# A change to a kernel

A Trainium2 kernel in raw Bass. Each change is traced through the code before it is run; then its result is given, and at the end why.

## The inputs

The reference program's inputs, by name, type and shape:

~~~text
x: float32 [8192, 64]
adj: float32 [8192, 8192]
L0_gnn_weight: float32 [64, 64]
L1_gnn_W1: float32 [64, 64]
L1_gnn_wih1: float32 [192, 64]
L1_gnn_whh1: float32 [192, 64]
L1_gnn_bih1: float32 [192]
L1_gnn_bhh1: float32 [192]
L1_gnn_W2: float32 [64, 64]
L1_gnn_wih2: float32 [192, 64]
L1_gnn_whh2: float32 [192, 64]
L1_gnn_bih2: float32 [192]
L1_gnn_bhh2: float32 [192]
~~~

## The kernel

This version passes the check below.

~~~python
import numpy as np
import concourse.bass as bass
from concourse import mybir
from concourse.alu_op_type import AluOpType as ALU
from contextlib import ExitStack
N, C = 8192, 64
P = 128
B = 512
NB = N // B
KT = B // P
BATCH = 4
BATCHES = NB // BATCH
RAW = 4
UNITS = 2
UW = KT * B // UNITS
SPL = 4
EPS = 1e-5
G = 4 * C
E1_TURNS = {"take": 2, "project": 1, "norm": 4, "root": 5, "h": 6, "turn": 5, "turned": 8, "y": 7, "y_halves": 10}
E1_LAST = {"take": 2, "project": 1, "norm": 3, "root": 4, "h": 4, "turn": 3, "turned": 5, "y": 4, "y_halves": 6}
G_TURNS = [
    {"old": 0, "take": 2, "sums": 1, "sigmoid": 3, "tanh": 4, "turn": 3, "turned": 5, "y": 4, "y_halves": 6},
    {"old": 0, "take": 2, "sums": 1, "sigmoid": 4, "tanh": 5, "turn": 4, "turned": 6, "y": 5, "y_halves": 7},
    {"old": 0, "take": 2, "sums": 1, "sigmoid": 4, "tanh": 5, "turn": 5, "turned": 7, "y": 6, "y_halves": 9},
]
Y1_TURNS = {"mean": -5, "square": -3, "var": -2, "root": -1, "h": -1, "hi": 0}
SPAN = 5
DEFER = (14, 13, 12)
DIAGONAL = {15: 5, 14: 4, 13: 2, 12: 1}
SPARE = (0.2, 1.6)
KEEP = 5
def mixed(some, others):
    at = [(i / len(some), 1, x) for i, x in enumerate(some)] + [(i / len(others), 0, x) for i, x in enumerate(others)]
    return [x for _, _, x in sorted(at, key=lambda y: y[:2])]
def plan():
    visits = []
    def visit(sweep, row, blocks):
        t0 = visits[-1][2] + len(visits[-1][3]) if visits else 0
        uses = [(product, own, r if not own else row) for r, _, todo in blocks for product, own in todo]
        done = 0
        marked = []
        for r, k, todo in blocks:
            marks = []
            for product, own in todo:
                use = uses[done]
                marks.append((product, own, use not in uses[:done], use not in uses[done + 1:]))
                done += 1
            marked.append((r, k, marks))
        blocks = marked
        begin = t0 + len(blocks)
        if visits:
            begin = max(begin, visits[-1][4] + SPAN)
        visits.append((sweep, row, t0, blocks, begin))
    visit(1, 0, [(0, k, [(1, True)]) for k in range(NB - 1, -1, -1)])
    for row in range(1, NB):
        two = [(row, k, [(1, True), (2, True)]) for k in range(row - 1)]
        one = [(row, k, [(1, True)]) for k in range(row, NB)]
        visit(1, row, (mixed(two, one) if two else one) + [(row, row - 1, [(1, True), (2, True)])])
    left = [list(range(row + 1 + (row in DEFER))) for row in range(NB)]
    diagonals = iter(range(NB - 1 - len(DIAGONAL), -1, -1))
    for row in range(NB - 1, -1, -1):
        aside = [(r, r, [(2, False)]) for _, r in zip(range(DIAGONAL.get(row, 0)), diagonals)]
        spare = round(SPARE[0] * (NB - 1 - row) + SPARE[1]) if row not in DIAGONAL else 4
        while spare > 0:
            known = [[k for k in left[r] if k >= row + 2] for r in range(NB)]
            sizes = [(min(len(known[r]), len(left[r]) - KEEP, spare, 4), len(left[r]), r) for r in range(NB)]
            sizes = [x for x in sizes if x[0] > 0 and (x[2], 3) not in [(r, p) for r, _, ((p, _),) in aside]]
            if not sizes:
                break
            size, _, r = max(sizes, key=lambda x: (x[0] if row in DIAGONAL else 0, x[1]))
            for k in known[r][-size:]:
                aside.append((r, k, [(3, False)]))
                left[r].remove(k)
            spare -= size
        own = [(row, k, [(2, True)] + [(3, True)] * (k not in left[row])) for k in range(NB - 1, row, -1)]
        diagonal = [(row, row, [(2, True)])] if row in DIAGONAL else []
        if row == NB - 1:
            visit(2, row, aside + diagonal)
        else:
            last = own[-1:] if row not in DEFER else diagonal
            rest = own[:-1] if row not in DEFER else own
            others = aside + (diagonal if row not in DEFER else [])
            visit(2, row, (mixed(rest, others) if rest else others) + last)
    long = sorted((r for r in range(NB) if len(left[r]) >= KEEP), key=lambda r: -len(left[r]))
    short = [r for r in range(NB) if len(left[r]) < KEEP]
    order = []
    while long or short:
        order += long[:1] + short[:1]
        long, short = long[1:], short[1:]
    for row in order:
        visit(3, row, [(row, k, [(3, True)]) for k in reversed(left[row])])
    return visits, visits[-1][2] + len(visits[-1][3])
def has_p3(row):
    return row < NB - 1 and not (row == NB - 2 and row in DEFER)
def asides(visits):
    found = []
    for _, _, t0, blocks, _ in visits:
        for t, (row, _, todo) in enumerate(blocks, t0):
            for product, own, _, closes in todo:
                if not own and closes:
                    found.append((t, len(found), row, product))
    return found
def build(nc, blocks, x, w0, w1, w2, wi1, wi2, wh1, wh2, ident_in, out):
    f32, f32r = mybir.dt.float32, mybir.dt.float32r
    ACT = mybir.ActivationFunctionType
    AX = mybir.AxisListType
    ctx = ExitStack()
    with ctx:
        def sb(name, shape, dt=f32):
            return ctx.enter_context(nc.sbuf_tensor(name, shape, dt))
        def pb(name, shape):
            return ctx.enter_context(nc.psum_tensor(name, shape, f32))
        def sem(name):
            return ctx.enter_context(nc.semaphore(name))
        ya = sb("ya", [P, NB, KT, 2 * C], f32r)
        yb = sb("yb", [P, NB, KT, 2 * C], f32r)
        part = sb("part", [P, NB, B])
        x1 = sb("x1", [P, NB, KT, C])
        hall = sb("hall", [P, NB, KT, C])
        raw = sb("raw", [P, RAW, UNITS, UW])
        hi = sb("hi", [P, SPL, UW], f32r)
        lo = sb("lo", [P, SPL, UW], f32r)
        w0s = sb("w0s", [P, C])
        w1s = sb("w1s", [C, C])
        w2s = sb("w2s", [C, C])
        wi = [sb("wi1s", [P, 3 * C]), sb("wi2s", [P, 3 * C])]
        wh = [sb("wh1s", [C + 2, G]), sb("wh2s", [C + 2, G])]
        ident = sb("ident", [P, P])
        mt = sb("mt", [P, B])
        ht = sb("ht", [C + 2, B])
        hs = sb("hs", [P, KT, C])
        dev = sb("dev", [P, KT, C])
        sq = sb("sq", [P, KT, C])
        st = sb("st", [P, 5, KT])
        rz = sb("rz", [P, KT, 2 * C])
        acc_a = pb("acc_a", [P, 2, B])
        acc_b = pb("acc_b", [P, 2, B])
        ps_g = pb("ps_g", [P, KT, G])
        ps_t = ps_g[:, :B // G, :].rearrange("p a b -> p (a b)")
        acc_c = pb("acc_c", [P, B])
        ps_y = pb("ps_y", [P, KT, P])
        ACC3 = [acc_b[:, 0, :], acc_a[:, 1, :], acc_b[:, 1, :], acc_a[:, 0, :]]
        ROWS = BATCH * KT
        def rows_of(buf, b):
            first = BATCH * (BATCHES - 1 - b)
            return buf[:, first:first + BATCH, :, :].rearrange("p a k c -> p (a k) c")
        def scratch(b, i):
            first = BATCH * (BATCHES - 1 - b) + i * BATCH // 2
            return part[:, first:first + BATCH // 2, :].rearrange("p a (k c) -> p (a k) c", c=C)
        def stat(b, i):
            return rz[:, b, i * ROWS:(i + 1) * ROWS]
        def spread(per_row):
            return per_row.unsqueeze(2).to_broadcast([P, ROWS, C])
        loaded = [sem(f"loaded{s}") for s in range(RAW)]
        hi_ready = sem("hi_ready")
        lo_ready = sem("lo_ready")
        used = sem("used")
        consts_in = sem("consts_in")
        x_in = [sem("x_in_right"), sem("x_in_rest")]
        ones_set = sem("ones_set")
        y1_mean = sem("y1_mean")
        y1_dev = sem("y1_dev")
        y1_sq = sem("y1_sq")
        y1_step = sem("y1_step")
        ln_step = sem("ln_step")
        var_ready = sem("var_ready")
        std_ready = sem("std_ready")
        h_ready = sem("h_ready")
        y1_hi = sem("y1_hi")
        y1_ready = sem("y1_ready")
        e1_mt = sem("e1_mt")
        e1_part = sem("e1_part")
        e1_agg = sem("e1_agg")
        e1_x1 = sem("e1_x1")
        e1_t = sem("e1_t")
        e1_ht = sem("e1_ht")
        e1_kept = sem("e1_kept")
        e1_y = sem("e1_y")
        e1_yhi = sem("e1_yhi")
        y2_ready = sem("y2_ready")
        g_old = sem("g_old")
        g_oldt = sem("g_oldt")
        g_oldht = sem("g_oldht")
        g_mt = sem("g_mt")
        g_part = sem("g_part")
        g_gates = sem("g_gates")
        g_rz = sem("g_rz")
        g_step = sem("g_step")
        g_narg = sem("g_narg")
        g_n = sem("g_n")
        g_h = sem("g_h")
        g_t = sem("g_t")
        g_ht = sem("g_ht")
        g_kept = sem("g_kept")
        g_y = sem("g_y")
        g_yhi = sem("g_yhi")
        y3_ready = sem("y3_ready")
        aside_part = sem("aside_part")
        stored = sem("stored")
        past_pool = sem("past_pool")
        block = ctx.enter_context(nc.Block())
        VISITS, T_END = plan()
        T_DONE = VISITS[-1][4] + 6
        def rows(sweep):
            found = [x for x in VISITS if x[0] == sweep]
            return [(row, o, t0, blocks_) for o, (_, row, t0, blocks_, _) in enumerate(found)]
        def ending(t):
            for v, (sweep, row, t0, blocks_, begin) in enumerate(VISITS):
                if begin <= t <= begin + 12:
                    if sweep == 1:
                        turn = E1_TURNS if row < NB - 1 else E1_LAST
                    else:
                        following = len(VISITS[v + 1][3]) if v + 1 < len(VISITS) else 0
                        turn = G_TURNS[(following >= 7) + (following >= 12)] if sweep == 2 else G_TURNS[1]
                    yield sweep, row, v % NB, t0 + len(blocks_), turn, t - begin
        @block.sync
        def _(sp):
            def load(row, k, t):
                sp.wait_ge(lo_ready, UNITS * (t + 1))
                sp.dma_start(raw[:, t % RAW, :, :].rearrange("p u w -> p (u w)"), blocks[row, k, :, :])\
                    .then_inc(loaded[t % RAW], 16)
            for _, _, t0, blocks_, _ in VISITS:
                for t, (row, k, _) in enumerate(blocks_, t0):
                    if t == RAW:
                        for dst, src in ((w0s[:C, :], w0), (w0s[C:, :], w0), (w1s[:, :], w1), (w2s[:, :], w2),
                                         (wi[0][:C, :], wi1), (wi[0][C:, :], wi1), (wi[1][:C, :], wi2),
                                         (wi[1][C:, :], wi2), (wh[0][:, :], wh1), (wh[1][:, :], wh2),
                                         (ident[:, :], ident_in)):
                            sp.dma_start(dst, src).then_inc(consts_in, 16)
                    load(row, k, t)
            sp.wait_ge(stored, 16 * NB)
        @block.scalar
        def _(act):
            act.dma_start(x1[:, NB - BATCH:, :, :], x[:, NB - BATCH:, :, :]).then_inc(x_in[0], 16)
            act.dma_start(x1[:, :NB - BATCH, :, :], x[:, :NB - BATCH, :, :]).then_inc(x_in[1], 16)
            def split(t):
                act.wait_ge(loaded[t % RAW], 16 * (t // RAW + 1))
                for u in range(UNITS):
                    slot = (UNITS * t + u) % SPL
                    act.wait_ge(used, UNITS * t + u + 1)
                    nc.scalar.copy(hi[:, slot, :], raw[:, t % RAW, u, :]).then_inc(hi_ready, 1)
            def root(row):
                act.wait_ge(var_ready, BATCHES + row + 1)
                nc.scalar.activation(st[:, 3, :], st[:, 2, :], ACT.Sqrt).then_inc(std_ready, 1)
            def transposed(src_sem, n, dst_sem):
                act.wait_ge(src_sem, n)
                nc.scalar.copy(ht[:C, :], ps_t[:C, :]).then_inc(dst_sem, 1)
            def y1_square(b):
                act.wait_ge(y1_dev, b + 1)
                nc.scalar.activation(scratch(b, 1), scratch(b, 0), ACT.Square).then_inc(y1_sq, 1)
            def y1_root(b):
                act.wait_ge(var_ready, b + 1)
                nc.scalar.activation(stat(b, 3), stat(b, 2), ACT.Sqrt).then_inc(std_ready, 1)
            def y1_hi_half(b):
                act.wait_ge(h_ready, b + 1)
                nc.scalar.copy(rows_of(ya, b)[:, :, :C], rows_of(hall, b)).then_inc(y1_hi, 1)
            def e1_part_save(row, end):
                act.wait_ge(used, UNITS * end + SPL)
                nc.scalar.copy(part[:, row, :], acc_b[:, row % 2, :]).then_inc(e1_part, 1)
            def e1_y_hi(row):
                act.wait_ge(e1_y, row + 1)
                nc.scalar.copy(yb[:, row, :, :C], ps_y[:, :, :C]).then_inc(e1_yhi, 1)
            def g_sig(e):
                act.wait_ge(g_gates, e + 1)
                nc.scalar.activation(rz[:, :, :], ps_g[:, :, :2 * C], ACT.Sigmoid).then_inc(g_rz, 1)
            def g_tanh(e):
                act.wait_ge(g_narg, e + 1)
                nc.scalar.activation(sq[:, :, :], sq[:, :, :], ACT.Tanh).then_inc(g_n, 1)
            def g_part_save(e, row):
                act.wait_ge(g_mt, e + 1)
                nc.scalar.copy(part[:, row, :], acc_a[:, row % 2, :]).then_inc(g_part, 1)
            def g_y_hi(e, row):
                act.wait_ge(g_y, e + 1)
                nc.scalar.copy(ya[:, row, :, :C], ps_y[:, :, :C]).then_inc(g_yhi, 1)
            y1_square(0)
            y1_root(0)
            y1_hi_half(0)
            for t in range(T_DONE):
                for b in range(1, BATCHES):
                    if t == BATCH * b + Y1_TURNS["square"]:
                        y1_square(b)
                    if t == BATCH * b + Y1_TURNS["root"]:
                        y1_root(b)
                    if t == BATCH * b + Y1_TURNS["hi"]:
                        y1_hi_half(b)
                for sweep, row, o, end, turn, at in ending(t):
                    if sweep == 1:
                        if at == turn["take"] and row > 0:
                            e1_part_save(row, end)
                        if at == turn["root"]:
                            root(row)
                        if at == turn["turned"]:
                            transposed(e1_t, row + 1, e1_ht)
                        if at == turn["y_halves"]:
                            e1_y_hi(row)
                    else:
                        e = o + NB * (sweep - 2)
                        if at == turn["take"]:
                            transposed(g_oldt, e + 1, g_oldht)
                            if sweep == 2 and has_p3(row):
                                g_part_save(e, row)
                        if at == turn["sigmoid"]:
                            g_sig(e)
                        if at == turn["tanh"]:
                            g_tanh(e)
                        if sweep == 2 and at == turn["turned"]:
                            transposed(g_t, e + 1, g_ht)
                        if sweep == 2 and at == turn["y_halves"]:
                            g_y_hi(e, row)
                if t < T_END:
                    split(t)
        @block.vector
        def _(dve):
            dve.sem_inc(lo_ready, UNITS * RAW)
            nc.vector.memset(ht[C:, :], 1.0).then_inc(ones_set, 1)
            def split(t):
                for u in range(UNITS):
                    slot = (UNITS * t + u) % SPL
                    dve.wait_ge(hi_ready, UNITS * t + u + 1)
                    nc.vector.tensor_tensor(lo[:, slot, :], raw[:, t % RAW, u, :], hi[:, slot, :].bitcast(f32),
                                            ALU.subtract).then_inc(lo_ready, 1)
            LN_STEPS = 6
            def ln_first(row):
                def step(i, ins):
                    ins.then_inc(ln_step, 1)
                    dve.wait_ge(ln_step, row * LN_STEPS + i)
                step(1, nc.vector.tensor_reduce(st[:, 0, :], x1[:, row, :, :], AX.X, ALU.add))
                step(2, nc.vector.tensor_scalar(st[:, 1, :], st[:, 0, :], -1.0 / C, None, ALU.mult))
                step(3, nc.vector.tensor_tensor(dev[:, :, :], x1[:, row, :, :],
                                                st[:, 1, :].unsqueeze(2).to_broadcast([P, KT, C]), ALU.add))
                step(4, nc.vector.tensor_tensor(sq[:, :, :], dev[:, :, :], dev[:, :, :], ALU.mult))
                step(5, nc.vector.tensor_reduce(st[:, 0, :], sq[:, :, :], AX.X, ALU.add))
                nc.vector.tensor_scalar(st[:, 2, :], st[:, 0, :], 1.0 / C, EPS, ALU.mult, ALU.add).then_inc(var_ready, 1)
            def ln_second(row):
                dve.wait_ge(std_ready, BATCHES + row + 1)
                nc.vector.reciprocal(st[:, 4, :], st[:, 3, :]).then_inc(ln_step, 1)
                dve.wait_ge(ln_step, row * LN_STEPS + 6)
                nc.vector.scalar_tensor_tensor(out=hs[:, :, :], in0=dev[:, :, :], scalar=0.0,
                                               in1=st[:, 4, :].unsqueeze(2).to_broadcast([P, KT, C]),
                                               op0=ALU.max, op1=ALU.mult).then_inc(h_ready, 1)
            def e1_take(row, end):
                dve.wait_ge(used, UNITS * end + SPL)
                nc.vector.tensor_copy(mt[:, :], acc_a[:, row % 2, :]).then_inc(e1_mt, 1)
                if row == 0:
                    nc.vector.memset(part[:, 0, :], 0.0).then_inc(e1_part, 1)
            def e1_norm(row):
                dve.wait_ge(e1_agg, row + 1)
                nc.vector.tensor_tensor(x1[:, row, :, :], x1[:, row, :, :], ps_y[:, :, :C], ALU.add)\
                    .then_inc(e1_x1, 1)
                dve.wait_ge(e1_x1, row + 1)
                ln_first(row)
            def e1_y_lo(row):
                dve.wait_ge(e1_kept, row + 1)
                dve.wait_ge(e1_yhi, row + 1)
                nc.vector.tensor_tensor(yb[:, row, :, C:], ps_y[:, :, :C], yb[:, row, :, :C].bitcast(f32),
                                        ALU.subtract).then_inc(y2_ready, 1)
            Y1_STEPS = 3
            def y1_do(b, i, ins):
                ins.then_inc(y1_step, 1)
                dve.wait_ge(y1_step, b * Y1_STEPS + i)
            def y1_means(b):
                y1_do(b, 1, nc.vector.tensor_reduce(stat(b, 0), rows_of(x1, b), AX.X, ALU.add))
                nc.vector.tensor_scalar(stat(b, 1), stat(b, 0), -1.0 / C, None, ALU.mult).then_inc(y1_mean, 1)
            def y1_var(b):
                dve.wait_ge(y1_sq, b + 1)
                y1_do(b, 2, nc.vector.tensor_reduce(stat(b, 0), scratch(b, 1), AX.X, ALU.add))
                nc.vector.tensor_scalar(stat(b, 2), stat(b, 0), 1.0 / C, EPS, ALU.mult, ALU.add).then_inc(var_ready, 1)
            def y1_h(b):
                dve.wait_ge(std_ready, b + 1)
                y1_do(b, 3, nc.vector.reciprocal(stat(b, 4), stat(b, 3)))
                nc.vector.scalar_tensor_tensor(out=rows_of(hall, b), in0=scratch(b, 0), scalar=0.0,
                                               in1=spread(stat(b, 4)), op0=ALU.max, op1=ALU.mult).then_inc(h_ready, 1)
            G_STEPS = 5
            def g_do(e, i, ins):
                ins.then_inc(g_step, 1)
                dve.wait_ge(g_step, e * G_STEPS + i)
            def g_take(e, row, end, acc, sums):
                dve.wait_ge(used, UNITS * end + SPL)
                if sums:
                    dve.wait_ge(aside_part, sums)
                nc.vector.tensor_tensor(mt[:, :], acc, part[:, row, :], ALU.add).then_inc(g_mt, 1)
                if e < NB and not has_p3(row):
                    dve.wait_ge(g_mt, e + 1)
                    nc.vector.memset(part[:, row, :], 0.0).then_inc(g_part, 1)
            def g_argument(e):
                dve.wait_ge(g_rz, e + 1)
                g_do(e, 1, nc.vector.tensor_tensor(sq[:, :, :], rz[:, :, :C], ps_g[:, :, 3 * C:], ALU.mult))
                nc.vector.tensor_tensor(sq[:, :, :], sq[:, :, :], ps_g[:, :, 2 * C:3 * C], ALU.add).then_inc(g_narg, 1)
            def g_state(e, row, last):
                def step(i, ins):
                    g_do(e, i, ins)
                dve.wait_ge(g_n, e + 1)
                step(2, nc.vector.tensor_tensor(dev[:, :, :], hs[:, :, :], sq[:, :, :], ALU.subtract))
                step(3, nc.vector.tensor_tensor(dev[:, :, :], dev[:, :, :], rz[:, :, C:], ALU.mult))
                step(4, nc.vector.tensor_tensor(dev[:, :, :], dev[:, :, :], sq[:, :, :], ALU.add))
                if last:
                    step(5, nc.vector.scalar_tensor_tensor(out=x1[:, row, :, :], in0=dev[:, :, :], scalar=0.0,
                                                           in1=x1[:, row, :, :], op0=ALU.max, op1=ALU.add))
                    dve.sem_inc(g_h, 1)
                else:
                    step(5, nc.vector.tensor_scalar(hs[:, :, :], dev[:, :, :], 0.0, None, ALU.max))
                    dve.sem_inc(g_h, 1)
            def take_aside(n, row, product, end):
                if product == 2:
                    dve.wait_ge(e1_part, row + 1)
                else:
                    dve.wait_ge(g_part, NB - row)
                if n:
                    dve.wait_ge(aside_part, n)
                dve.wait_ge(used, UNITS * end + SPL)
                nc.vector.tensor_tensor(part[:, row, :], acc_c[:, :], part[:, row, :], ALU.add).then_inc(aside_part, 1)
            def g_y_lo(e, row):
                dve.wait_ge(g_yhi, e + 1)
                nc.vector.tensor_tensor(ya[:, row, :, C:], ps_y[:, :, :C], ya[:, row, :, :C].bitcast(f32),
                                        ALU.subtract).then_inc(y3_ready, 1)
            closed = {t + 1: (n, row, product) for t, n, row, product in asides(VISITS)}
            sums_of = {(row, product): n + 1 for n, row, product in closed.values()}
            dve.wait_ge(x_in[0], 16)
            y1_means(0)
            dve.wait_ge(y1_mean, 1)
            nc.vector.tensor_tensor(scratch(0, 0), rows_of(x1, 0), spread(stat(0, 1)), ALU.add).then_inc(y1_dev, 1)
            y1_var(0)
            y1_h(0)
            for t in range(T_DONE):
                for b in range(1, BATCHES):
                    if t == max(0, BATCH * b + Y1_TURNS["mean"]):
                        if b == 1:
                            dve.wait_ge(x_in[1], 16)
                        y1_means(b)
                    if t == BATCH * b + Y1_TURNS["var"]:
                        y1_var(b)
                    if t == BATCH * b + Y1_TURNS["h"]:
                        y1_h(b)
                for sweep, row, o, end, turn, at in ending(t):
                    if sweep == 1:
                        if at == turn["take"]:
                            e1_take(row, end)
                        if at == turn["norm"]:
                            e1_norm(row)
                        if at == turn["h"]:
                            ln_second(row)
                        if at == turn["y_halves"]:
                            e1_y_lo(row)
                    else:
                        e = o + NB * (sweep - 2)
                        if at == turn["take"]:
                            acc = acc_b[:, (row + 1) % 2, :] if sweep == 2 else ACC3[o % 4]
                            g_take(e, row, end, acc, sums_of.get((row, sweep), 0))
                        if at == turn["sigmoid"]:
                            g_argument(e)
                        if at == turn["tanh"]:
                            g_state(e, row, sweep == 3)
                        if sweep == 2 and at == turn["y_halves"]:
                            g_y_lo(e, row)
                if t - 1 in closed:
                    take_aside(*closed[t - 1], t - 1)
                if t < T_END:
                    split(t)
        @block.gpsimd
        def _(pool):
            for b in range(BATCHES):
                if b + 1 < BATCHES:
                    pool.wait_ge(y1_mean, b + 2)
                    if b == 0:
                        pool.wait_ge(y1_dev, 1)
                    nc.gpsimd.tensor_tensor(scratch(b + 1, 0), rows_of(x1, b + 1), spread(stat(b + 1, 1)),
                                            ALU.add).then_inc(y1_dev, 1)
                pool.wait_ge(y1_hi, b + 1)
                for k in range(NB - 1 - BATCH * b, NB - 1 - BATCH * (b + 1), -1):
                    nc.gpsimd.tensor_tensor(ya[:, k, :, C:], hall[:, k, :, :],
                                            ya[:, k, :, :C].bitcast(f32), ALU.subtract).then_inc(y1_ready, 1)
            pool.wait_ge(y1_ready, NB)
            with pool.Fori(0, NB) as e:
                pool.wait_ge(h_ready, BATCHES + e + 1)
                pool.sem_inc(past_pool, 1)
                nc.gpsimd.tensor_copy(hall[:, e, :, :], hs[:, :, :]).then_inc(e1_kept, 1)
            def fetch(e, row):
                nc.gpsimd.tensor_copy(hs[:, :, :], hall[:, row, :, :]).then_inc(g_old, 1)
            pool.wait_ge(e1_kept, NB)
            pool.wait_ge(e1_t, NB)
            fetch(0, NB - 1)
            with pool.Fori(0, NB - 1) as e:
                pool.wait_ge(g_h, e + 1)
                pool.sem_inc(past_pool, 1)
                nc.gpsimd.tensor_copy(hall[:, NB - 1 - e, :, :], hs[:, :, :]).then_inc(g_kept, 1)
                pool.wait_ge(g_kept, e + 1)
                pool.sem_inc(past_pool, 1)
                pool.wait_ge(g_t, e + 1)
                pool.sem_inc(past_pool, 1)
                fetch(e + 1, NB - 2 - e)
            pool.wait_ge(g_h, NB)
            nc.gpsimd.tensor_copy(hall[:, 0, :, :], hs[:, :, :]).then_inc(g_kept, 1)
            pool.wait_ge(g_kept, NB)
            pool.wait_ge(g_t, NB)
            order = [row for row, *_ in rows(3)]
            fetch(NB, order[0])
            def store(row):
                pool.dma_start(out[row, :, :], x1[:, row, :, :]).then_inc(stored, 16)
            for o in range(1, NB):
                pool.wait_ge(g_h, NB + o)
                fetch(NB + o, order[o])
                store(order[o - 1])
            pool.wait_ge(g_h, 2 * NB)
            store(order[-1])
        @block.tensor
        def _(pe):
            pe.sem_inc(used, SPL)
            def product(t, parts):
                for u in range(UNITS):
                    slot = (UNITS * t + u) % SPL
                    pe.wait_ge(lo_ready, UNITS * (t + RAW) + u + 1)
                    for i in range(KT // UNITS):
                        kt = KT // UNITS * u + i
                        for y, k, acc, opens, closes in parts:
                            for half in (hi, lo):
                                last = nc.tensor.matmul(acc, y[:, k, kt, :], half[:, slot, i * B:(i + 1) * B],
                                                        start=opens and kt == 0 and half is hi,
                                                        stop=closes and kt == KT - 1 and half is lo)
                    last.then_inc(used, 1)
            def transpose_state(sem_done):
                for i in range(KT):
                    last = nc.tensor.transpose(ps_t[:C, i * P:(i + 1) * P], hs[:, i, :], ident[:, :])
                last.then_inc(sem_done, 1)
            def times(dst, lhs, rows, w, sem_done):
                for i in range(KT):
                    last = nc.tensor.matmul(dst[:, i, :C], lhs[:rows, i * P:(i + 1) * P], w[:rows, :],
                                            start=True, stop=True)
                last.then_inc(sem_done, 1)
            def e1_project(e):
                pe.wait_ge(e1_mt, e + 1)
                times(ps_y, mt, P, w0s, e1_agg)
            def e1_transpose(e):
                pe.wait_ge(h_ready, BATCHES + e + 1)
                transpose_state(e1_t)
            def e1_next(e):
                pe.wait_ge(e1_ht, e + 1)
                times(ps_y, ht, C, w1s, e1_y)
            def g_old_transpose(e):
                pe.wait_ge(g_old, e + 1)
                transpose_state(g_oldt)
            def g_sums(e, layer):
                pe.wait_ge(g_mt, e + 1)
                pe.wait_ge(g_oldht, e + 1)
                for i in range(KT):
                    nc.tensor.matmul(ps_g[:, i, :], ht[:, i * P:(i + 1) * P], wh[layer][:, :], start=True, stop=False)
                    last = nc.tensor.matmul(ps_g[:, i, :3 * C], mt[:, i * P:(i + 1) * P], wi[layer][:, :],
                                            start=False, stop=True)
                last.then_inc(g_gates, 1)
            def g_transpose(e):
                pe.wait_ge(g_h, e + 1)
                transpose_state(g_t)
            def g_next(e):
                pe.wait_ge(g_ht, e + 1)
                times(ps_y, ht, C, w2s, g_y)
            def accumulator(sweep, row, o, product):
                if product == 1:
                    return acc_a[:, row % 2, :]
                if sweep == 3:
                    return ACC3[o % 4]
                if product == 2:
                    return acc_b[:, (row + sweep - 1) % 2, :]
                return acc_a[:, row % 2, :]
            def row_may_begin(sweep, row, o):
                if sweep == 1 and row >= 2:
                    pe.wait_ge(e1_part, row - 1)
                if sweep == 2 and o < 2:
                    pe.wait_ge(e1_part, NB - 1 + o)
                if sweep == 2 and o >= 2:
                    pe.wait_ge(g_part, o - 1)
                if sweep == 3:
                    if o == 0:
                        pe.wait_ge(g_mt, NB - 1)
                    elif o == 1:
                        pe.wait_ge(g_part, NB - 1)
                    elif o == 2:
                        pe.wait_ge(g_mt, NB)
                    elif o == 3:
                        pe.wait_ge(g_part, NB)
                    else:
                        pe.wait_ge(g_mt, NB + o - 3)
            def own_steps(t):
                for sweep, row, o, end, turn, at in ending(t):
                    if sweep == 1:
                        if at == turn["project"]:
                            e1_project(row)
                        if at == turn["turn"]:
                            e1_transpose(row)
                        if at == turn["y"]:
                            e1_next(row)
                    else:
                        e = o + NB * (sweep - 2)
                        if at == turn["old"]:
                            g_old_transpose(e)
                        if at == turn["sums"]:
                            g_sums(e, sweep - 2)
                        if sweep == 2 and at == turn["turn"]:
                            g_transpose(e)
                        if sweep == 2 and at == turn["y"]:
                            g_next(e)
            y2_seen = 0
            y3_seen = 0
            sums_aside = 0
            for v, (sweep, row, t0, blocks_, _) in enumerate(VISITS):
                row_may_begin(sweep, row, v % NB)
                for t, (row_, k, todo) in enumerate(blocks_, t0):
                    parts = []
                    for product_, own, opens, closes in todo:
                        if product_ == 1 and row == 0:
                            pe.wait_ge(y1_ready, NB - k)
                        if product_ == 2 and k + 1 > y2_seen:
                            y2_seen = k + 1
                            pe.wait_ge(y2_ready, y2_seen)
                        if product_ == 3 and NB - k > y3_seen:
                            y3_seen = NB - k
                            pe.wait_ge(y3_ready, y3_seen)
                        if own:
                            acc = accumulator(sweep, row, v % NB, product_)
                        else:
                            acc = acc_c[:, :]
                            if opens and sums_aside:
                                pe.wait_ge(aside_part, sums_aside)
                            sums_aside += opens
                        parts.append((yb if product_ == 2 else ya, k, acc, opens, closes))
                    product(t, parts)
                    if t == NB - 1:
                        pe.wait_ge(consts_in, 16 * 11)
                    own_steps(t)
            for t in range(T_END, T_DONE):
                own_steps(t)
def kernel(x, adj, L0_gnn_weight, L1_gnn_W1, L1_gnn_wih1, L1_gnn_whh1, L1_gnn_bih1, L1_gnn_bhh1,
           L1_gnn_W2, L1_gnn_wih2, L1_gnn_whh2, L1_gnn_bih2, L1_gnn_bhh2):
    import concourse.bacc as bacc
    from concourse.bass_utils import run_bass_kernel_spmd
    def lay(a):
        return np.ascontiguousarray(np.asarray(a))
    def hidden(whh, bih, bhh):
        a = np.zeros((C + 2, G), np.float32)
        whh_t = np.asarray(whh).T
        a[:C, :2 * C] = whh_t[:, :2 * C]
        a[:C, 3 * C:] = whh_t[:, 2 * C:]
        a[C, :3 * C] = np.asarray(bih)
        a[C + 1, :2 * C] = np.asarray(bhh)[:2 * C]
        a[C + 1, 3 * C:] = np.asarray(bhh)[2 * C:]
        return a
    blocks = lay(np.asarray(adj).reshape(NB, B, NB, KT, P).transpose(0, 2, 4, 3, 1)).reshape(NB, NB, P, KT * B)
    arrays = {
        "blocks": blocks,
        "x": lay(np.asarray(x).reshape(NB, KT, P, C).transpose(2, 0, 1, 3)),
        "w0": lay(L0_gnn_weight), "w1": lay(L1_gnn_W1), "w2": lay(L1_gnn_W2),
        "wi1": lay(np.asarray(L1_gnn_wih1).T), "wi2": lay(np.asarray(L1_gnn_wih2).T),
        "wh1": hidden(L1_gnn_whh1, L1_gnn_bih1, L1_gnn_bhh1),
        "wh2": hidden(L1_gnn_whh2, L1_gnn_bih2, L1_gnn_bhh2),
        "ident": np.eye(P, dtype=np.float32),
    }
    nc = bacc.Bacc("TRN2", target_bir_lowering=False, num_devices=1)
    args = [nc.dram_tensor(f"in_{n}", a.shape, mybir.dt.from_np(a.dtype), kind="ExternalInput").ap()
            for n, a in arrays.items()]
    out = nc.dram_tensor("out_x", (NB, P, KT * C), mybir.dt.float32, kind="ExternalOutput").ap()
    build(nc, *args, out)
    r = run_bass_kernel_spmd(nc, [{f"in_{n}": a for n, a in arrays.items()}], core_ids=[0])
    got = r.results[0]["out_x"]
    return got.reshape(NB, P, KT, C).transpose(0, 2, 1, 3).reshape(N, C)
~~~

## The check

Each version is built for the chip and then run in the instruction-level simulator with its race detector on. The run must end, and the outputs must be finite and agree with the reference within bounds. A version can fail by a data race, a semaphore race, a deadlock, NaN or inf, wrong values, a read of memory that it has not written, or a refusal by the build. The simulator fills memory that was never written with NaN and refuses most reads of bytes that still belong to an earlier tile.

## Change 1, to the kernel above

~~~diff
--- before.py
+++ after.py
@@ -228,6 +228,9 @@
                                          (ident[:, :], ident_in)):
                             sp.dma_start(dst, src).then_inc(consts_in, 16)
                     load(row, k, t)
+            last = VISITS[-1][1]
+            sp.wait_ge(g_h, 2 * NB)
+            sp.dma_start(out[last, :, :], x1[:, last, :, :]).then_inc(stored, 16)
             sp.wait_ge(stored, 16 * NB)
         @block.scalar
         def _(act):
@@ -500,8 +503,6 @@
                 pool.wait_ge(g_h, NB + o)
                 fetch(NB + o, order[o])
                 store(order[o - 1])
-            pool.wait_ge(g_h, 2 * NB)
-            store(order[-1])
         @block.tensor
         def _(pe):
             pe.sem_inc(used, SPL)
~~~

### Trace

1. Hunks in order.
   - Hunk 1, `@block.sync`: after all loads, SP gets `last = VISITS[-1][1]`, a wait `g_h >= 2 * NB` (32), and one DMA from `x1[:, last, :, :]` to `out[last, :, :]` that adds 16 to `stored`.
   - Hunk 2, `@block.gpsimd`: the final wait `g_h >= 32` and `store(order[-1])` go away. No buffer, bank or shape changes.

2. Is the same row stored, once? Pool's `order` comes from `rows(3)`, which filters `VISITS` by sweep 3 in order. Sweep 3 is visited last, so `order[15]` equals `VISITS[-1][1]`. Pool's loop runs o=1..15 and stores `order[0]`, the middle trip o=8 stores `order[7]`, and o=15 stores `order[14]`. SP stores `order[15]`. The `long`/`short` lists partition all 16 rows, so every row of `out` is written exactly once and the two queues write disjoint DRAM.

3. Does `g_h >= 32` mean that the x1 row has landed? For e=31, `g_state` runs with `last=True`. Its step 5 writes `x1[:, row, :, :]` with `.then_inc(g_step, 1)`, and `g_do` then waits `g_step >= 31*5+5 = 160`. Each e adds 5 in total: step 1 in `g_argument` and steps 2 to 5 in `g_state`. Thus 160 needs the final write itself. Only after that wait comes `dve.sem_inc(g_h, 1)`. A sequencer increment alone would not prove completion, but the preceding wait supplies the proof.

4. Can g_h reach 32 early? Its only increments are one per `g_state`, 16 in sweep 2 and 16 in sweep 3, all on the DVE. The 32nd is the last visit's. `T_DONE = begin + 6` lets t reach begin+5, and sweep 3 uses `G_TURNS[1]` with tanh at 5, so the final call does occur.

5. Are there other accesses to that x1 row? The ACT-issued load is covered by the DVE's `x_in` waits. `e1_norm` updates it much earlier on the DVE, and Pool's `y1_dev` read precedes the `y1` chain that the DVE waits for. Nothing writes the row after e=31. The new read is ordered after the last writer.

6. Could SP's new wait block something? It stands after every `load`, so no load sits behind it. The constants were issued at t == RAW. The last visit's gates need Pool's `fetch(31, order[15])`, which waits `g_h >= 31`, and PE, ACT and DVE work; none of it needs `stored` or a later SP instruction. The DVE reaches 32, SP issues its DMA, then waits for `stored`. No cycle appears.

7. What did the removed wait protect on Pool? After `wait_ge(g_h, 32)` came only the removed store. Pool's last instructions are now wait 31, `fetch(31, ...)` into `hs`, and `store(order[14])`. The `hs` refill still waits until e=30 has finished reading it. `x1` row `order[14]` was completed before g_h became 31. No other instruction loses protection.

8. Does sharing `stored` between a SWDGE and an HWDGE queue create a semaphore race? Pool contributes 15*16 = 240 and SP 16, total 256. The only wait is `sp.wait_ge(stored, 16 * NB)` = 256. The Trainium skill's DMA page warns that two in-flight DMAs sharing a semaphore can satisfy an intermediate threshold with each other's engine completions, and that HWDGE may post 16-k at once. Here the threshold equals the sum of everything, so any missing completion leaves it below 256. The order between the queues therefore does not matter, and there is no clear.

9. Is the DMA legal on SP? Source is SBUF `[128, 4, 64]` f32, destination DRAM `[128, 256]` f32: 256 elements per partition on each side, no cast, transpose or accumulation, which HWDGE can carry. Dim 0 is the 128 partitions, and each partition holds 1 KiB contiguous, so the descriptor limit is far away. The differing ranks match Pool's own `store` operands; equal element order makes the values land identically. Whether the builder treats rank differently on SP is not shown. The name `last` is local to the SP function.

10. Weighing: no fault was found. The riskiest new access is SP's read of the final x1 row, closed by `dve.wait_ge(g_step, e * G_STEPS + i)` before `dve.sem_inc(g_h, 1)` and SP's `g_h >= 32`. The mixed-queue counting of `stored` is closed by a wait for the complete sum. The forecast is that this version passes.

Verdict before the run: it passes the check (chance of passing: 86 in 100).

### Result

The version failed with a semaphore race.

~~~text
SemaphoreRace: SP (I-1126) increments semaphore 149:stored from 240 to 256 and is not ordered after Pool (I-15832)'s wait for it >= 240, which can be met by Pool (I-7560) (incremented it to 16), Pool (I-7563) (incremented it to 32), Pool (I-7566) (incremented it to 48), Pool (I-7569) (incremented it to 64), Pool (I-7572) (incremented it to 80), Pool (I-7575) (incremented it to 96), Pool (I-7578) (incremented it to 112), Pool (I-7581) (incremented it to 128), Pool (I-7584) (incremented it to 144), Pool (I-7587) (incremented it to 160), Pool (I-7590) (incremented it to 176), Pool (I-7593) (incremented it to 192), Pool (I-7596) (incremented it to 208), Pool (I-7599) (incremented it to 224), Pool (I-7602) (incremented it to 240) and also by Pool (I-7563) (incremented it to 32), Pool (I-7566) (incremented it to 48), Pool (I-7569) (incremented it to 64), Pool (I-7572) (incremented it to 80), P
~~~

## Trying a fix

Pool's 15 calls of `store` raise `stored` by 16 each, to 240, the number in Pool's wait I-15832. No printed Pool line waits on `stored`, so that wait is likely one that the build adds for Pool's own DMAs. The SP increment I-1126, from 240 to 256, is the changed `sp.dma_start(out[last, :, :], ...)`. SP orders it after `g_h >= 32`, and neither after Pool's wait nor after the stores that the wait counts. Step 8 looked only at SP's wait for 256. The message is cut within its second list of Pool increments. A repair must keep SP's increment off Pool's count. A separate semaphore does so without holding the last store behind the earlier ones. SP then waits for 240 on `stored` and 16 on the new one. No other printed semaphore is raised by DMAs of two engines.

~~~diff
--- before.py
+++ after.py
@@ -199,4 +199,5 @@
         stored = sem("stored")
         past_pool = sem("past_pool")
+        last_stored = sem("last_stored")
         block = ctx.enter_context(nc.Block())
         VISITS, T_END = plan()
@@ -231,6 +232,7 @@
             last = VISITS[-1][1]
             sp.wait_ge(g_h, 2 * NB)
-            sp.dma_start(out[last, :, :], x1[:, last, :, :]).then_inc(stored, 16)
-            sp.wait_ge(stored, 16 * NB)
+            sp.dma_start(out[last, :, :], x1[:, last, :, :]).then_inc(last_stored, 16)
+            sp.wait_ge(stored, 16 * (NB - 1))
+            sp.wait_ge(last_stored, 16)
         @block.scalar
         def _(act):
~~~

Only Pool now raises `stored`, to exactly 240, and only SP raises `last_stored`, to 16, so no increment can run past another queue's wait. SP still waits for all 16 rows. One more semaphore is needed, which should fit. The remaining risk is a second fault hidden by the first, perhaps at another wait that the code does not print; the data order through `g_h` looks sound. Chance of passing: 93 in 100.

The patched version passed the check.

The run confirms that separate semaphores remove the race, and the check found no second fault; the patched version was not run on a chip. The origin of Pool's wait remains a guess, as the try marks with "likely". The patch cures the fault and keeps the change whole: SP still issues the last store and waits for all 16. It costs one more semaphore and one more SP wait.

## Why change 1 failed

For a wait for at least a count, another increment is safe if it is ordered after the wait, or after the increments that the wait counted. The message reports a breach of this rule. Before the change Pool issued every store, so no other engine's DMA raised `stored`.

For a chip, the Trainium skill's DMA page says that a shared semaphore lets another DMA's completions fill a count, so Pool could pass early. What Pool does after that wait is not printed, so harm is unclear.

The trace in hindsight. Step 8 went wrong: "The only wait is `sp.wait_ge(stored, 16 * NB)` = 256." It took the written waits for all the waits in the program. Step 7 makes the same slip in "Pool's last instructions are now wait 31, `fetch(31, ...)` into `hs`, and `store(order[14])`". Its "No other instruction loses protection." is false too, since Pool's wait on `stored` can now be met by an increment from SP.

The sum argument is sound for a threshold of 256, but it says nothing about a smaller one. Step 8 even cited the warning about DMAs sharing a semaphore, then dismissed it on that one wait. Its conclusion that the order between the queues "does not matter" is therefore false, and step 10 repeats it in "The mixed-queue counting of `stored` is closed by a wait for the complete sum."

The printed code did show the warning sign: `.then_inc(stored, 16)` stood both in `store` on Pool and in the new SP line, with nothing ordering the two. The Pool wait itself is not in the printed source; the message shows it.

To carry over. When a DMA moves to another issuing engine, check whether its completion semaphore is still incremented by the old one. Sharing is a risk for a wait if an increment that it does not count is ordered neither after the wait nor after the increments that it counts. A final wait for the full sum does not protect a wait for one engine's partial sum, which the built program may hold even where the source writes none.
